# A change to a kernel

A Trainium2 kernel in raw Bass. Each change is traced through the code before it is run; then its result is given, and at the end why.

## The inputs

From the reference program:

~~~python
kernel_name = 'mk_conv_attn_hybrid_d2_conv_nhwc1024_r4_ac42e3'
~~~

The reference program's inputs, by name, type and shape:

~~~text
x: float32 [16, 16, 16, 256]
L0_conv_t: float32 [16]
L0_conv_weights1: float32 [16, 16, 16, 2]
L0_conv_ke_weights: float32 [4, 8, 32]
L0_conv_ke_bias: float32 [1, 1, 32]
L1_attn_W_q: float32 [256, 256]
L1_attn_W_k: float32 [256, 256]
L1_attn_W_v: float32 [256, 256]
L1_attn_W_o: float32 [256, 256]
L1_ffn_router_w: float32 [256, 8]
L1_ffn_w_fc: float32 [8, 256, 1024]
L1_ffn_w_proj: float32 [8, 1024, 256]
~~~

## The kernel

This version passes the check below. Parts that the changes do not touch are left out, as marked.

~~~python
from contextlib import ExitStack
import numpy as np
import concourse.bass as bass
from concourse import mybir
F32 = mybir.dt.float32
BF16 = mybir.dt.bfloat16
F32R = mybir.dt.float32r
I32 = mybir.dt.int32
ALU = mybir.AluOpType
ACT = mybir.ActivationFunctionType
AX_X = mybir.AxisListType.X
P = 128
B, HT, WI, D = 16, 16, 16, 256
TOK = B * HT * WI
SEQ = HT * WI
NT = TOK // P
DH = D // P
MODES = 16
MC = 2 * MODES
NG = WI * MC // P
HEADS, MIDCH = 4, 32
# ... lines 22 to 25 left out
E, DFF = 8, 1024
FC = DFF // P
PICKS = 2
PAIRS = B // 2
EARLY_PAIRS = PAIRS - 2
PT = NT // PAIRS
# ... lines 32 to 35 left out
ROW = D + E + 1
REGION = TOK + GS
LATE = 3
# ... lines 39 to 43 left out
TWO_PI = 2.0 * np.pi
PI_LOW = 3.1415925
def two_pi_parts():
    parts, rest = [], TWO_PI
# ... lines 48 to 53 left out
CONV_PARTS = (NG * WI * 2, NG * WI * 2, 3 * MC, DH * MC, P, 2)
# ... lines 55 to 58 left out
def constants():
# ... lines 60 to 73 left out
    half = MIDCH // 2
# ... lines 75 to 89 left out
def hybrid_block(nc, x_tok_d, x_ch_d, time_in_d, conv_in_d, w_in_d, attn_in_d, w_ffn_d, c_ident_d, c_idft_d, c_fill_d,
                 c_ids_d, c_numbers_d, out_d, slots_d):
    with ExitStack() as ctx:
# ... lines 93 to 113 left out
        def at(name, shape, dt=F32):
            return place("attention", name, shape, dt)
# ... lines 116 to 121 left out
        def sem(name):
            return ctx.enter_context(nc.semaphore(name))
# ... lines 124 to 134 left out
        mixr_w, mixi_w, masks, dft, group, bias = split(conv_in[:, :], CONV_PARTS)
# ... lines 136 to 138 left out
        idft = cv("idft", [MC, D])
        w_in = cv("w_in", [P, 4, DH, D])
# ... lines 141 to 165 left out
        x = at("x", [P, NT, D])
# ... lines 167 to 170 left out
        experts = experts.rearrange("p (n t e) -> p n t e", n=2, t=PT)
# ... lines 172 to 175 left out
        idft_parts = at("idft_parts", [3 * MC, D], F32R)
        ids = at("ids", [P, NT], I32)
        fill = place("sent", "fill", [P, 2, ROW])
        rows = place("sent", "rows", [P, NT, ROW])
        spec = at("spec", [MC, TOK])
        qk_w = at("qk_w", [P, DH, D])
        vo_w = at("vo_w", [P, DH, D])
# ... lines 183 to 188 stand in the diff
        g_t = at("g_t", [P, DH, SEQ])
        v_b = at("v_b", [P, 2, D])
        p_b = at("p_b", [P, 3 * P])
        p_t = at("p_t", [P, 3 * P])
        nmax = at("nmax", [P, 2])
        rsum = at("rsum", [P, 2])
        rinv = at("rinv", [P, 2])
        logits = at("logits", [P, PT, E])
        hot = at("hot", [P, PICKS, PT, E])
        cand = at("cand", [P, PT, E])
        rest = at("rest", [P, PT, E])
        best = at("best", [P, PICKS, PT])
        key = at("key", [P, PT])
        gap = at("gap", [P, PT])
        ratio = at("ratio", [P, PT])
        pick_w = at("pick_w", [P, PICKS, PT])
        part = at("part", [P, PICKS, PT, E])
        picked = at("picked", [P, PT, E])
        before = at("before", [P, PT, E])
        where = at("where", [P, PT, E])
        slot_f = at("slot_f", [P, PICKS, PT])
        slot = place("always", "slot", [P, PAIRS, PICKS, PT], I32)
# ... lines 211 to 219 left out
        w_ffn = place("weights", "w_ffn", [P, E, DH * DFF + FC * D])
# ... lines 221 to 223 left out
        pj_hi, pj_lo = (ff(n, [P, FC, D], F32R) for n in ("pj_hi", "pj_lo"))
        h_hi, h_lo = (ff(n, [P, FC, GS], F32R) for n in ("h_hi", "h_lo"))
        x_hi, x_lo = (ff(n, [P, DH, GS], F32R) for n in ("x_hi", "x_lo"))
        y = ff("y", [P, 2, D])
        psT1, psT2, psG, psV, psS, psP, psO, psI = banks = [ps(n) for n in (
            "psT1", "psT2", "psG", "psV", "psS", "psP", "psO", "psI")]
        ld_emb, ld_qkvo, ld_conv, ld_attn, ld_ident, ld_idft = (
            sem(n) for n in ("ld_emb", "ld_qkvo", "ld_conv", "ld_attn", "ld_ident", "ld_idft"))
        ld_x = [sem("ld_x_first"), sem("ld_x_rest")]
        ld_xc = [sem(f"ld_xc{c}") for c in range(CHUNKS)]
        emb_step, emb_ready, sin_ready, temb_mm, temb_step, temb_ready = (
            sem(n) for n in ("emb_step", "emb_ready", "sin_ready", "temb_mm", "temb_step", "temb_ready"))
        mix_built, wabs_step, wabs_ready, norm_mm, inv_step, inv_ready = (
            sem(n) for n in ("mix_built", "wabs_step", "wabs_ready", "norm_mm", "inv_step", "inv_ready"))
        qkvo_mm, qkvo_ready = sem("qkvo_mm"), sem("qkvo_ready")
        gn_step, gn_stats, gn_mm, gn_var, gn_sd, gn_rs, gn_done, gn_done_dve = (
            sem(n) for n in ("gn_step", "gn_stats", "gn_mm", "gn_var", "gn_sd", "gn_rs", "gn_done", "gn_done_dve"))
        dft_mm, z_ready, mix_mm, spec_ready = (sem(n) for n in ("dft_mm", "z_ready", "mix_mm", "spec_ready"))
# ... lines 242 to 249 stand in the diff
            sem(n) for n in ("mask_ready", "nmax_ready", "probs_ready", "pt_mm", "pt_ready", "pv_mm", "rinv_ready"))
        x2_ready, xn2_ready, t2_mm, xn2t_ready, r_mm, logits_ready = (
            sem(n) for n in ("x2_ready", "xn2_ready", "t2_mm", "xn2t_ready", "r_mm", "logits_ready"))
        power_ready = sem("power_ready")
        ld_route, ld_numbers, ids_ready, pick_step, ones_ready = (
            sem(n) for n in ("ld_route", "ld_numbers", "ids_ready", "pick_step", "ones_ready"))
        pool_passed, dve_passed, sp_passed, act_passed = (
            sem(n) for n in ("pool_passed", "dve_passed", "sp_passed", "act_passed"))
        top_step, gap_ready, ratio_ready, weights_ready, before_ready = (
            sem(n) for n in ("top_step", "gap_ready", "ratio_ready", "weights_ready", "before_ready"))
        where_mm, where_read, slot_step, slot_ready, x2_stored = (
            sem(n) for n in ("where_mm", "where_read", "slot_step", "slot_ready", "x2_stored"))
        scattered_early, scattered_ending = sem("scattered_early"), sem("scattered_ending")
        spec_lower = sem("spec_lower")
        wabs_summed, exp_loaded = sem("wabs_summed"), sem("exp_loaded")
        need_step, slots_complete, late_ready = sem("need_step"), sem("slots_complete"), sem("late_ready")
        rows_ready = sem("rows_ready")
        counts_mm, plan_step, plan_ready, filled_up, idle_stored = (
            sem(n) for n in ("counts_mm", "plan_step", "plan_ready", "filled_up", "idle_stored"))
        ld_w = sem("ld_w")
        xg_loaded, xg_t_mm, x_hi_ready, x_lo_ready, meta_read, up_mm, gelu_done, h_hi_ready, h_ready = (
            sem(n) for n in ("xg_loaded", "xg_t_mm", "x_hi_ready", "x_lo_ready", "meta_read", "up_mm", "gelu_done", "h_hi_ready", "h_ready"))
        fc_hi_ready, fc_lo_ready, pj_hi_ready, pj_lo_ready, down_mm, y_ready, id_ready, y_added = (
            sem(n) for n in ("fc_hi_ready", "fc_lo_ready", "pj_hi_ready", "pj_lo_ready", "down_mm", "y_ready", "id_ready", "y_added"))
# ... lines 274 to 276 left out
        def on(b):
            return not isinstance(b, int) or 0 <= b < B
        def later(b):
            return not isinstance(b, int) or b > 0
# ... lines 281 to 284 left out
        def slots_there(eng):
            eng.wait_ge(scattered_early, SENT * EARLY_PAIRS)
            eng.wait_ge(scattered_ending, SENT * (PAIRS - EARLY_PAIRS))
            eng.wait_ge(filled_up, 16 * E)
        def load_group(eng, g):
            at_row = eng.value_load(table[0:1, 1, bass.ds(g, 1)], min_val=0, max_val=IDLE_ROW)
            eng.dma_start(xg[:, :, :], slots_d[bass.ds(at_row, GS)].rearrange("(s p) r -> p s r", p=P)).then_inc(xg_loaded, 16)
# ... lines 292 to 296 left out
        SENT = 16 * PT * PICKS
        NORM_TILES = slice(0, 2), slice(2, 4)
        def ending(j):
            return j >= EARLY_PAIRS
        def counts_bank(j):
            return psG if ending(j) else psT2
        def g_on(g):
            return not isinstance(g, int) or 0 <= g < GROUPS
        def run_groups(eng, body):
            body(0, 0)
            pairs = (GROUPS - 2) // 2
            with eng.Fori(0, pairs) as i:
                body(i * 2 + 1, 1)
                body(i * 2 + 2, 0)
            for g in range(1 + 2 * pairs, GROUPS):
                body(g, g % 2)
        def on_pair(j):
# ... lines 314 to 320 stand in the diff
            sp.dma_start(time_in[:, :], time_in_d).then_inc(ld_emb, 16)
            sp.dma_start(conv_in[:, :], conv_in_d).then_inc(ld_conv, 16)
            for c in range(CHUNKS):
                n = TOK // CHUNKS
                sp.dma_start(xc[:, :, c * n:(c + 1) * n],
                             x_ch_d.rearrange("(h p) n -> p h n", p=P)[:, :, c * n:(c + 1) * n]).then_inc(ld_xc[c], 16)
# ... lines 327 to 330 left out
            for n, at in enumerate((slice(0, NT // 4), slice(NT // 4, NT))):
# ... lines 332 to 336 left out
            sp.dma_start(slots_d[IDLE_ROW:IDLE_ROW + GS].rearrange("(s p) r -> p s r", p=P), fill[:, :, :]).then_inc(idle_stored, 16)
            sp.dma_start(out_d[TOK:TOK + GS].rearrange("(s p) d -> p s d", p=P), fill[:, :, 0:D]).then_inc(x2_stored, 16)
# ... lines 339 to 344 left out
            with sp.Fori(0, B) as b:
                sp.wait_ge(x2_ready, b * 2 + 2)
                sp.dma_start(out_d[bass.ds(b * SEQ, SEQ)].rearrange("(s p) d -> p s d", p=P),
                             x[:, bass.ds(b * 2, 2), :]).then_inc(x2_stored, 16)
            sp.wait_ge(plan_ready, 2)
            for e in range(E):
                at_row = sp.value_load(tail[0:1, e:e + 1], min_val=e * REGION, max_val=e * REGION + TOK)
                sp.dma_start(slots_d[bass.ds(at_row, GS)].rearrange("(s p) r -> p s r", p=P),
# ... lines 353 to 370 left out
        def _(pool):
# ... lines 372 to 375 left out
            for src, dst, m in ((mixr_w, mix_r, 0), (mixi_w, mix_i, 1)):
                for g in range(NG):
                    nc.gpsimd.tensor_tensor(
                        dst[:, g], src[:, g].unsqueeze(2).broadcast_to([P, WI, MODES, 2]),
                        masks[:, m].rearrange("p (a x c) -> p a x c", a=1, c=2).broadcast_to([P, WI, MODES, 2]),
                        ALU.mult).then_inc(mix_built, 1)
            pool.wait_ge(wabs_summed, 1)
            nc.gpsimd.tensor_tensor(
                mix_abs[:, :], wabs_sum[:, :].rearrange("p (o x c) -> p o x c", x=1, c=1).broadcast_to([P, WI, MODES, 2]),
                masks[:, 2].rearrange("p (a x c) -> p a x c", a=1, c=2).broadcast_to([P, WI, MODES, 2]),
                ALU.mult).then_inc(mix_built, 1)
# ... lines 387 to 392 left out
            nc.gpsimd.tensor_tensor(idft_parts[MC:2 * MC, :], idft[:, :], idft_parts[0:MC, :].bitcast(F32),
                                    ALU.subtract).then_inc(idft_ready, 1)
# ... lines 395 to 397 left out
            def rsqrt(b, norm):
                t = NORM_TILES[norm]
                pool.wait_ge(var_ready[norm], b + 1)
                nc.gpsimd.tensor_tensor(rs[:, t], rs[:, t], power[:, t], ALU.pow).then_inc(rs_ready[norm], 1)
            def split_spec(b):
                this = spec[:, bass.ds(b * SEQ, SEQ)]
                pool.wait_ge(idft_mm, b)
                gate()
                nc.gpsimd.tensor_copy(spec_parts[0:MC, :], this).then_inc(spec_upper, 1)
                pool.wait_ge(spec_upper, b + 1)
                gate()
                nc.gpsimd.tensor_tensor(spec_parts[2 * MC:, :], this, spec_parts[0:MC, :].bitcast(F32),
# ... lines 410 to 440 stand in the diff
            run_attention(pool, pool_slot)
            def add(g):
                if later(g):
                    pool.wait_ge(y_added, g * 32)
                pool.wait_ge(meta_read, g * 2 + 2)
                gate()
                nc.gpsimd.tensor_copy(add_id[:, :], slot_id[:, bass.ds(g, 1), :]).then_inc(id_ready, 1)
# ... lines 448 to 450 left out
                for s in range(2):
                    nc.gpsimd.indirect_dma_start(
                        out_d, bass.IndirectOffsetOnAxis(ap=add_id[:, s:s + 1], axis=0), y[:, s, :], None,
                        compute_op=ALU.add).then_inc(y_added, 16)
            def proj_lower(g):
                e = pool.value_load(table[0:1, 0, bass.ds(g, 1)], min_val=0, max_val=E - 1)
                for a in range(2):
                    pool.wait_ge(pj_hi_ready, g * 2 + a + 1)
                    nc.gpsimd.tensor_tensor(
                        pj_lo[:, 4 * a:4 * a + 4, :],
                        w_ffn[:, bass.ds(e, 1), (2 + a) * DFF:(3 + a) * DFF].rearrange("p a (c d) -> p (a c) d", d=D),
                        pj_hi[:, 4 * a:4 * a + 4, :].bitcast(F32), ALU.subtract).then_inc(pj_lo_ready, 1)
# ... lines 463 to 473 left out
        def _(act):
# ... lines 475 to 480 left out
            for c in range(CHUNKS):
# ... lines 482 to 484 left out
                for n in range(CT if c < CHUNKS - 1 else CT // 2):
                    tile = gn_tile(c, n)
                    nc.scalar.activation(tile, tile, ACT.Identity, scale=grs[:, c, n:n + 1],
                                         bias=gnb[:, c, n:n + 1]).then_inc(gn_done, 1)
            act.wait_ge(temb_ready, 1)
            nc.scalar.activation(tpow[:, :], tabs[:, :], ACT.Exp, scale=-1.0).then_inc(exp_loaded, 1)
# ... lines 491 to 493 left out
            def copy(out, src, done, **kw):
                nc.scalar.activation(out, src, ACT.Copy, **kw).then_inc(done, 1)
            def normed_in(b):
                act.wait_ge(t1_mm, b + 1)
                if later(b):
                    act.wait_ge(s_mm, b)
                copy(xn_t[:, :, :], psT1[:, :], xnt_ready)
            def keys_in(b):
                act.wait_ge(g_mm, b + 1)
                copy(g_t[:, :, :], psG[:, :], gt_ready, scale=float(D) ** -0.5)
            def router_in(b):
                act.wait_ge(t2_mm, b + 1)
                if later(b):
                    act.wait_ge(r_mm, b)
                copy(xn2_t[:, :, :], psT2[:, :], xn2t_ready)
            def probs_out(b):
                act.wait_ge(pt_mm, b + 1)
                if later(b):
                    act.wait_ge(pv_mm, b)
                copy(p_t[:, :], psP[:, 0:3 * P], pt_ready)
            def values(b):
                act.wait_ge(v_mm, b + 1)
                if later(b):
                    act.wait_ge(pv_mm, b)
                copy(v_b[:, :, :], psV[:, :], v_ready)
            def pick_ratio(j):
                act.wait_ge(gap_ready, j + 1)
                if later(j):
                    act.wait_ge(weights_ready, j)
                nc.scalar.activation(ratio[:, :], gap[:, :], ACT.Exp).then_inc(ratio_ready, 1)
            def softmax(b):
                act.wait_ge(nmax_ready, b + 1)
                if later(b):
                    act.wait_ge(pt_mm, b)
                    act.wait_ge(rinv_ready, b)
                nc.scalar.activation(p_b[:, 0:P], psS[:, 0:P], ACT.Exp, bias=nmax[:, 0:1],
                                     accum_out=rsum[:, 0:1]).then_inc(probs_ready, 1)
                nc.scalar.activation(p_b[:, P:3 * P], psS[:, P:3 * P], ACT.Exp, bias=nmax[:, 1:2],
                                     accum_out=rsum[:, 1:2]).then_inc(probs_ready, 1)
# ... lines 533 to 555 stand in the diff
            def fc_upper(g, par):
                e = expert_of(g)
                landed = act.value_load(table[0:1, 2, bass.ds(g, 1)], min_val=16, max_val=16 * E)
                if not isinstance(g, int) or g > 1:
                    act.wait_ge(up_mm, g * 4 - 4)
                act.wait_ge(ld_w, landed)
                for a in range(DH):
                    copy(fc_hi[par][:, a, :], w_ffn[:, bass.ds(e, 1), a * DFF:(a + 1) * DFF].rearrange("p a f -> p (a f)"),
                         fc_hi_ready)
            def proj_upper(g, a):
                e = expert_of(g)
                if later(g):
                    act.wait_ge(down_mm, g * 2 + a - 1)
                copy(pj_hi[:, 4 * a:4 * a + 4, :],
                     w_ffn[:, bass.ds(e, 1), (2 + a) * DFF:(3 + a) * DFF].rearrange("p a (c d) -> p (a c) d", d=D),
                     pj_hi_ready)
            def x_upper(g):
                act.wait_ge(xg_t_mm, g + 1)
                if later(g):
# ... lines 575 to 579 left out
            def outputs(g):
                act.wait_ge(down_mm, g * 2 + 2)
                if later(g):
                    act.wait_ge(y_added, g * 32)
                for s, bank in enumerate((psP, psO)):
                    nc.scalar.activation(y[:, s, :], bank[:, 0:D], ACT.Copy,
                                         scale=slot_w[:, bass.ds(g, 1), s]).then_inc(y_ready, 1)
# ... lines 587 to 606 left out
            act.wait_ge(scattered_early, SENT * EARLY_PAIRS)
# ... lines 608 to 619 left out
        def _(dve):
# ... lines 621 to 639 left out
            v.scalar_tensor_tensor(a, a, angles[:, 1:2], near, ALU.mult, ALU.add).then_inc(emb_ready, 1)
            dve.wait_ge(ld_conv, 16)
            flat = mixr_w[:, :, :, :].rearrange("p g o c -> p (g o) c")
            v.tensor_tensor(sq[:, :, :], flat, flat, ALU.mult).then_inc(wabs_step, 1)
            dve.wait_ge(wabs_step, 1)
            v.tensor_tensor(wsq[:, :], sq[:, :, 0], sq[:, :, 1], ALU.add).then_inc(wabs_step, 1)
            def time_weights():
# ... lines 647 to 651 left out
                v.tensor_tensor(tsq[:, :, :], temb[:, :, :], temb[:, :, :], ALU.mult).then_inc(temb_step, 1)
# ... lines 653 to 664 left out
            def gn_moments(c):
# ... lines 666 to 669 left out
                gn_link(v.tensor_tensor(gsq[:, c, :], mean, mean, ALU.mult))
                v.tensor_tensor(var, var, gsq[:, c, :], ALU.add).then_inc(gn_stats, 1)
            def gn_variance(c):
                dve.wait_ge(gn_mm, c + 1)
                gn_link(v.tensor_copy(ggm[:, c, :, :], psO[:, 0:2 * CT]))
                gn_link(v.tensor_tensor(gsq[:, c, :], ggm[:, c, :, 0], ggm[:, c, :, 0], ALU.mult))
                gn_link(v.tensor_tensor(gvar[:, c, :], ggm[:, c, :, 1], gsq[:, c, :], ALU.subtract))
                v.tensor_scalar(gvar[:, c, :], gvar[:, c, :], GN_EPS, None, ALU.add).then_inc(gn_var, 1)
            def gn_scale(c):
                dve.wait_ge(gn_sd, c + 1)
                gn_link(v.reciprocal(grs[:, c, :], gsd[:, c, :]))
                v.scalar_tensor_tensor(gnb[:, c, :], ggm[:, c, :, 0], -1.0, grs[:, c, :], ALU.mult, ALU.mult).then_inc(gn_rs, 1)
# ... lines 682 to 698 left out
            for n in range(CT // 2, CT):
                tile = gn_tile(CHUNKS - 1, n)
                v.tensor_scalar(tile, tile, ggm[:, CHUNKS - 1, n, 0:1], grs[:, CHUNKS - 1, n:n + 1], ALU.subtract,
                                ALU.mult).then_inc(gn_done_dve, 1)
# ... lines 703 to 705 left out
            for g in range(NG):
                dve.wait_ge(dft_mm, g + 1)
                for z, c in ((zr, 0), (zi, 1)):
                    v.tensor_tensor(z[:, g, :, :], banks[g][:, 0:B * HT],
                                    temb[:, c:c + 1, :].broadcast_to([P, B, HT]), ALU.mult).then_inc(z_ready, 1)
            dve.wait_ge(inv_ready, 1)
            for o in range(WI):
# ... lines 713 to 716 left out
                v.tensor_tensor(spec[:, :].rearrange("p (b t o) -> p b t o", b=B, o=WI)[:, :, :, o],
                                banks[4 + og][quarter, 0:B * HT],
                                inv[quarter, og * HT:(og + 1) * HT].unsqueeze(1).broadcast_to([32, B, HT]),
                                ALU.mult).then_inc(spec_ready, 1)
            def tiles_of(b):
                return x[:, bass.ds(b * 2, 2), :]
            def conv_out(b):
                dve.wait_ge(idft_mm, b + 1)
                v.tensor_tensor(tiles_of(b), psI[:, :], tiles_of(b), ALU.add).then_inc(x1_ready, 1)
            def sums_inverse(b):
                dve.wait_ge(probs_ready, b * 2 + 2)
                v.reciprocal(rinv[:, :], rsum[:, :]).then_inc(rinv_ready, 1)
            def attn_out(b):
                dve.wait_ge(pv_mm, b + 1)
                dve.wait_ge(rinv_ready, b + 1)
                x_in = tiles_of(b)
                for s in range(2):
                    v.scalar_tensor_tensor(x_in[:, s, :], psO[:, s * D:(s + 1) * D], rinv[:, s:s + 1], x_in[:, s, :],
                                           ALU.mult, ALU.add).then_inc(x2_ready, 1)
# ... lines 736 to 752 stand in the diff
                    dve.wait_ge(probs_ready, b * 2)
                v.tensor_reduce(nmax[:, 0:1], psS[:, 0:P], AX_X, ALU.max, negate=True)
                v.tensor_reduce(nmax[:, 1:2], psS[:, P:3 * P], AX_X, ALU.max, negate=True).then_inc(nmax_ready, 1)
            def wide(a):
                return a.unsqueeze(2).broadcast_to([P, PT, E])
            def logits_in(b, half, where_too):
                dve.wait_ge(r_mm, b + 1)
# ... lines 760 to 775 stand in the diff
                    then(v.tensor_reduce(key[:, :], cand[:, :, :], AX_X, ALU.max))
# ... lines 777 to 783 stand in the diff
                assert count[0] == STEPS
            def count_picks(j):
                if later(j):
                    dve.wait_ge(where_mm, j)
                    v.tensor_tensor(before[:, 0], before[:, PT - 1], picked[:, PT - 1], ALU.add).then_inc(before_ready, 1)
                else:
                    v.memset(before[:, 0], 0.0).then_inc(before_ready, 1)
                dve.wait_ge(before_ready, j * (PT + 1) + 1)
                v.tensor_tensor(picked[:, :, :], hot[:, 0], hot[:, 1], ALU.add).then_inc(before_ready, 1)
                for t in range(1, PT):
                    dve.wait_ge(before_ready, j * (PT + 1) + t + 1)
                    v.tensor_tensor(before[:, t], before[:, t - 1], picked[:, t - 1], ALU.add).then_inc(before_ready, 1)
            def weigh(j):
                STEPS = 5
                count = [0]
                def then(ins):
                    count[0] += 1
                    ins.then_inc(pick_step, 1)
                    dve.wait_ge(pick_step, j * STEPS + count[0])
# ... lines 803 to 805 left out
                then(v.tensor_tensor(pick_w[:, 1, :], ratio[:, :], pick_w[:, 0, :], ALU.mult))
                v.tensor_tensor(part[:, 0], hot[:, 0], wide(pick_w[:, 0, :]), ALU.mult).then_inc(pick_step, 1)
                count[0] += 1
                then(v.tensor_tensor(part[:, 1], hot[:, 1], wide(pick_w[:, 1, :]), ALU.mult))
                assert count[0] == STEPS
                v.tensor_tensor(rows[:, j * PT:(j + 1) * PT, ROW_W:ROW_W + E], part[:, 0], part[:, 1], ALU.add).then_inc(weights_ready, 1)
                dve.wait_ge(weights_ready, j + 1)
            def find_slots(j):
                dve.wait_ge(where_mm, j + 1)
                v.tensor_tensor(where[:, :, :], counts_bank(j)[:, WHERE:WHERE + PT * E], experts[:, 1], ALU.add).then_inc(where_read, 1)
                dve.wait_ge(where_read, j + 1)
                for n in range(PICKS):
                    v.tensor_tensor(part[:, n], hot[:, n], where[:, :, :], ALU.mult).then_inc(slot_step, 1)
                dve.wait_ge(slot_step, j * 3 + 2)
                v.tensor_reduce(slot_f[:, :, :], part[:, :, :, :], AX_X, ALU.add).then_inc(slot_step, 1)
                dve.wait_ge(slot_step, j * 3 + 3)
                v.tensor_copy(slot[:, j], slot_f[:, :, :]).then_inc(slot_ready, 1)
            def need_of_first():
                v.tensor_scalar(need[:, :], where[:, 0, 0:1], float(GS), -1.0,
                                ALU.is_ge, ALU.mult).then_inc(need_step, 1)
                dve.wait_ge(need_step, 1)
# ... lines 827 to 856 stand in the diff
                    for s in range(2):
                        alone(x2_ready, k * 2 + s - 1)
# ... lines 859 to 880 stand in the diff
            dve.wait_ge(spec_upper, 1)
            v.tensor_tensor(spec_parts[2 * MC:, :], spec[:, 0:SEQ], spec_parts[0:MC, :].bitcast(F32),
                            ALU.subtract).then_inc(spec_lower, 1)
            dve.wait_ge(ld_x[0], 16)
            run_attention(dve, dve_slot)
            plan_steps = [0]
# ... lines 887 to 891 left out
            step(v.tensor_tensor(before[:, 0], before[:, PT - 1], picked[:, PT - 1], ALU.add))
# ... lines 893 to 898 left out
            step(v.tensor_scalar(n_groups, n_slots, 1.0 / GS, 127.5 / GS, ALU.mult, ALU.add))
            step(v.tensor_scalar(n_groups, n_groups, MAGIC, None, ALU.add))
            step(v.tensor_scalar(n_groups, n_groups, MAGIC, None, ALU.subtract))
            step(v.tensor_tensor_scan(ends, ones, n_groups, 0.0, ALU.mult, ALU.add))
# ... lines 903 to 905 left out
            step(v.tensor_tensor(past_end[:, :, :], past[:, :, :], all_ends, ALU.mult))
            step(v.tensor_reduce(plan[:, 0, :], past[:, :, :], AX_X, ALU.add))
            step(v.tensor_reduce(plan[:, 1, :], past_end[:, :, :], AX_X, ALU.max))
            step(v.tensor_tensor(plan[:, 1, :], numbers[:, :, 0], plan[:, 1, :], ALU.subtract))
            step(v.tensor_scalar(plan[:, 2, :], plan[:, 0, :], float(E), float(GS), ALU.is_lt, ALU.mult))
            step(v.tensor_tensor(plan[:, 1, :], plan[:, 1, :], plan[:, 2, :], ALU.mult))
            step(v.scalar_tensor_tensor(plan[:, 1, :], plan[:, 0, :], float(REGION), plan[:, 1, :], ALU.mult, ALU.add))
# ... lines 913 to 915 left out
            step(v.tensor_scalar(plan[:, 2, :], plan[:, 3, :], float(E - LATE), float(-E), ALU.is_ge, ALU.mult))
            step(v.scalar_tensor_tensor(plan[:, 2, :], plan[:, 3, :], float(LATE), plan[:, 2, :], ALU.add, ALU.add))
            step(v.tensor_copy(table[:, 0, :], plan[:, 2, :]))
            step(v.tensor_scalar(plan[:, 3, :], plan[:, 3, :], 16.0, 16.0, ALU.mult, ALU.add))
            v.tensor_copy(table[:, 2, :], plan[:, 3, :]).then_inc(plan_ready, 1)
            for n in range(LATE - 1):
                first = ends[:, E - LATE + n - 1:E - LATE + n]
                step(v.tensor_scalar(behind_f[:, n:n + 1], first, 1.0, float(LATE_BEHIND[n]), ALU.max, ALU.min))
            step(v.tensor_scalar(behind_f[:, :], behind_f[:, :], 16.0, None, ALU.mult))
            v.tensor_copy(late_need[:, :], behind_f[:, :]).then_inc(late_ready, 1)
            def expert_of(g):
                return dve.value_load(table[0:1, 0, bass.ds(g, 1)], min_val=0, max_val=E - 1)
            def lower(out, whole, upper, done):
                v.tensor_tensor(out, whole, upper.bitcast(F32), ALU.subtract).then_inc(done, 1)
            def fc_lower(g, par, e):
                for a in range(DH):
                    dve.wait_ge(fc_hi_ready, g * 2 + a + 1)
                    lower(fc_lo[par][:, a, :], w_ffn[:, bass.ds(e, 1), a * DFF:(a + 1) * DFF].rearrange("p a f -> p (a f)"),
# ... lines 934 to 943 left out
            def slot_meta(g):
                at = dve.value_load(table[0:1, 3, bass.ds(g, 1)], min_val=0, max_val=E - 1) + ROW_W
                alone(xg_loaded, g * 16 + 16)
                v.tensor_copy(slot_w[:, bass.ds(g, 1), :].rearrange("p a s -> p s a"), xg[:, :, bass.ds(at, 1)]).then_inc(meta_read, 1)
                v.tensor_copy(slot_id[:, bass.ds(g, 1), :].rearrange("p a s -> p s a"),
# ... lines 949 to 968 left out
        def _(pe):
# ... lines 970 to 973 left out
            mm(psT1[:, HT:2 * HT], temb_iw[:, :], emb[:, :], start=True, stop=True).then_inc(temb_mm, 1)
# ... lines 975 to 1027 left out
            def idft_of(b):
                pe.wait_ge(spec_upper_act, b + 1)
                pe.wait_ge(spec_lower, b + 1)
                if later(b):
                    pe.wait_ge(x1_ready, b)
                for s in range(2):
                    ins = mm(psI[:, s * D:(s + 1) * D], spec_parts[:, s * P:(s + 1) * P], idft_parts[:, :], start=True, stop=True)
                ins.then_inc(idft_mm, 1)
            def transposes(b, rows_in, bank, ready, done, bank_read, pairs_read=None):
                pe.wait_ge(ready, b * 2 + 2)
                if later(b):
                    pe.wait_ge(bank_read, b)
                if pairs_read is not None:
                    pe.wait_ge(where_read, pairs_read)
                for hh in range(DH):
                    for s in range(2):
                        ins = nc.tensor.transpose(bank[:, hh * SEQ + s * P:hh * SEQ + (s + 1) * P],
                                                  rows_in[:, s, hh * P:(hh + 1) * P], ident[:, :])
                ins.then_inc(done, 1)
            def query_keys(b):
                pe.wait_ge(xnt_ready, b + 1)
                if later(b):
# ... lines 1050 to 1055 left out
            def values(b):
                pe.wait_ge(xnt_ready, b + 1)
                if later(b):
                    pe.wait_ge(v_ready, b)
                for s in range(2):
                    for hh in range(DH):
                        ins = mm(psV[:, s * D:(s + 1) * D], xn_t[:, hh, s * P:(s + 1) * P], vo_w[:, hh, :],
                                 start=(hh == 0), stop=(hh == DH - 1))
                ins.then_inc(v_mm, 1)
            def route(b):
                pe.wait_ge(xn2t_ready, b + 1)
                for s in range(2):
                    for hh in range(DH):
                        ins = mm(psT2[:, s * E:(s + 1) * E], xn2_t[:, hh, s * P:(s + 1) * P],
                                 router[:, hh, :], start=(hh == 0), stop=(hh == DH - 1))
                ins.then_inc(r_mm, 1)
            def count_before(j):
                pe.wait_ge(before_ready, (j + 1) * (PT + 1))
                if ending(j):
                    pe.wait_ge(gt_ready, B)
                    pe.wait_ge(where_read, j)
                bank = counts_bank(j)[:, WHERE:WHERE + PT * E]
                mm(bank, counting[:, 0, :], picked[:, :, :], start=True, stop=False)
                mm(bank, counting[:, 1, :], before[:, :, :], start=False, stop=True).then_inc(where_mm, 1)
            def scores(b):
                pe.wait_ge(gt_ready, b + 1)
                if later(b):
                    pe.wait_ge(probs_ready, b * 2)
                for s in range(2):
                    block = psS[:, s * P:(2 * s + 1) * P]
                    q = [g_t[:, hh, s * P:(s + 1) * P] for hh in range(DH)]
                    keys = [xn_t[:, hh, 0:(s + 1) * P] for hh in range(DH)]
                    mm(block, q[0], keys[0], start=True, stop=False)
                    mm(block[:, s * P:(s + 1) * P], ident_16[:, :], causal_16[:, :], start=False, stop=False)
                    ins = mm(block, q[1], keys[1], start=False, stop=True)
                ins.then_inc(s_mm, 1)
            def probs_t(b):
                pe.wait_ge(probs_ready, b * 2 + 2)
                if later(b):
                    pe.wait_ge(pt_ready, b)
                for n in range(3):
                    ins = nc.tensor.transpose(psP[:, n * P:(n + 1) * P], p_b[:, n * P:(n + 1) * P], ident[:, :])
                ins.then_inc(pt_mm, 1)
            def attend(b):
                pe.wait_ge(pt_ready, b + 1)
                pe.wait_ge(v_ready, b + 1)
                if later(b):
                    pe.wait_ge(x2_ready, b * 2)
# ... lines 1104 to 1134 stand in the diff
            pe.wait_ge(mask_ready, 2)
            run_attention(pe, pe_slot)
            pe.wait_ge(plan_step, 1)
            pe.wait_ge(where_read, PAIRS)
            mm(psS[:, 0:E], counting[:, 1, :], before[:, 0], start=True, stop=True).then_inc(counts_mm, 1)
            def three(w_hi, w_lo, m_hi, m_lo):
                return (w_hi, m_hi), (w_hi, m_lo), (w_lo, m_hi)
            def x_transposes(g):
                pe.wait_ge(xg_loaded, g * 16 + 16)
                if later(g):
# ... lines 1145 to 1150 left out
            def up(g, par):
                pe.wait_ge(x_lo_ready, g + 1)
                pe.wait_ge(fc_lo_ready, g * 2 + 2)
                for f in range(FC):
                    c = f // 2
                    if f % 2 == 0 and later(g):
# ... lines 1157 to 1165 left out
            def down(g):
                if later(g):
                    pe.wait_ge(y_ready, g * 2)
                for f in range(FC):
# ... lines 1170 to 1173 left out
                    for s, bank in enumerate((psP, psO)):
                        for n, (w, m) in enumerate(three(h_hi, h_lo, pj_hi, pj_lo)):
                            ins = mm(bank[:, 0:D], w[:, f, s * P:(s + 1) * P], m[:, f, :],
# ... lines 1177 to 1186 left out
def laid_out(i):
    f = {n: np.asarray(a) for n, a in i.items()}
    flat = f["x"].reshape(TOK, D)
    w = f["L0_conv_weights1"]
    swapped = w[..., ::-1]
    mixr = np.stack([w, swapped], axis=3)
    mixi = np.stack([swapped, w], axis=3)
    def rows(a):
# ... lines 1195 to 1203 left out
    bias = np.broadcast_to(kb[None, :, None, :], (4, MODES, 2, 2)).reshape(P, 2)
    w_fc = f["L1_ffn_w_fc"].reshape(E, DH, P, DFF).transpose(0, 2, 1, 3).reshape(E, P, DH * DFF)
    w_proj = f["L1_ffn_w_proj"].reshape(E, FC, P, D).transpose(0, 2, 1, 3).reshape(E, P, FC * D)
    w_ffn = np.concatenate([w_fc, w_proj], axis=2)
# ... lines 1208 to 1232 left out
~~~

## The check

Each version is built for the chip and then run in the instruction-level simulator with its race detector on. The run must end, and the outputs must be finite and agree with the reference within bounds. A version can fail by a data race, a semaphore race, a deadlock, NaN or inf, wrong values, a read of memory that it has not written, or a refusal by the build. The simulator fills memory that was never written with NaN and refuses most reads of bytes that still belong to an earlier tile. The race detector takes semaphore waits and drains, with what follows from them, as order. Queue order serves between TensorE's matmuls and transposes, except in the row-tile case below; on another engine it does not order a compute instruction's write after an earlier compute instruction's read, whatever the distance. It also counts as data races, when nothing orders them, two engines on one PSUM bank and 32-partition quadrant, reads included; two matmuls from different row tiles of one tiling mode into one bank and quadrant; and two Pool instructions in which different Q7 cores both read or both write the same 16 partitions, the cores being counted from each operand's start partition. A wait on an engine's compute instruction covers its earlier compute instructions. Most reads of SBUF or PSUM bytes last written under another tensor's name are refused, padding included.

## Change 1, to the kernel above

~~~diff
--- before.py
+++ after.py
@@ -183,6 +183,7 @@
         st = at("st", [P, 4, 6])
         mv = at("mv", [P, 4, 2])
         rs = at("rs", [P, 4])
+        shift = at("shift", [P, 4])
         xn = at("xn", [P, 2, D])
         xn_t = at("xn_t", [P, DH, SEQ])
         xn2_t = at("xn2_t", [P, DH, SEQ])
@@ -242,8 +243,8 @@
         idft_step, idft_ready = sem("idft_step"), sem("idft_ready")
         spec_upper, spec_upper_act, idft_mm, x1_ready, xn_ready = (
             sem(n) for n in ("spec_upper", "spec_upper_act", "idft_mm", "x1_ready", "xn_ready"))
-        stats_ready, mv_ready, var_ready, rs_ready = (
-            [sem(f"{n}{norm}") for norm in (1, 2)] for n in ("stats_ready", "mv_ready", "var_ready", "rs_ready"))
+        stats_ready, mv_ready, var_ready, rs_ready, shift_ready = (
+            [sem(f"{n}{norm}") for norm in (1, 2)] for n in ("stats_ready", "mv_ready", "var_ready", "rs_ready", "shift_ready"))
         t1_mm, xnt_ready, g_mm, gt_ready, v_mm, v_ready, s_mm = (
             sem(n) for n in ("t1_mm", "xnt_ready", "g_mm", "gt_ready", "v_mm", "v_ready", "s_mm"))
         mask_ready, nmax_ready, probs_ready, pt_mm, pt_ready, pv_mm, rinv_ready = (
@@ -314,7 +315,7 @@
             return 0 <= j < PAIRS
         def run_attention(eng, body):
             for k in range(-1, B + 6):
-                body(k, k % 2, (k - 4) // 2)
+                body(k)
         block = ctx.enter_context(nc.Block())
         @block.sync
         def _(sp):
@@ -410,31 +411,29 @@
                                         ALU.subtract).then_inc(spec_lower, 1)
                 pool.wait_ge(spec_lower, b + 1)
                 gate()
-            def scatter(b, s):
+            def scatter(b, s, n):
                 j, t = b // 2, 2 * b + s
                 pool.wait_ge(xn2_ready, t + 1)
                 pool.wait_ge(weights_ready, j + 1)
                 pool.wait_ge(slot_ready, j + 1)
                 gate()
-                done = scattered_ending if ending(j) else scattered_early
-                for n in range(PICKS):
-                    nc.gpsimd.indirect_dma_start(
-                        slots_d, bass.IndirectOffsetOnAxis(ap=slot[:, j, n, t % PT:t % PT + 1], axis=0), rows[:, t, :],
-                        None).then_inc(done, 16)
-            def pool_slot(k, odd, j):
-                first = k == -1
-                if first:
+                nc.gpsimd.indirect_dma_start(
+                    slots_d, bass.IndirectOffsetOnAxis(ap=slot[:, j, n, t % PT:t % PT + 1], axis=0), rows[:, t, :],
+                    None).then_inc(scattered_ending if ending(j) else scattered_early, 16)
+            def pool_slot(k):
+                if on(k + 2):
                     split_spec(k + 2)
                 if on(k + 1):
                     rsqrt(k + 1, 0)
-                if on(k + 2) and not first:
-                    split_spec(k + 2)
                 if on(k - 6):
-                    scatter(k - 6, 1)
+                    scatter(k - 6, 1, 0)
+                    scatter(k - 6, 1, 1)
+                if on(k - 5):
+                    scatter(k - 5, 0, 0)
                 if on(k - 1):
                     rsqrt(k - 1, 1)
                 if on(k - 5):
-                    scatter(k - 5, 0)
+                    scatter(k - 5, 0, 1)
             pool.wait_ge(ld_route, 16 * 2)
             nc.gpsimd.tensor_copy(rows[:, :, ROW_ID].bitcast(I32), ids[:, :]).then_inc(ids_ready, 1)
             pool.wait_ge(ids_ready, 1)
@@ -533,23 +532,39 @@
             def upper_spec(b):
                 act.wait_ge(idft_mm, b)
                 copy(spec_parts[MC:2 * MC, :], spec[:, bass.ds(b * SEQ, SEQ)], spec_upper_act)
-            def act_slot(k, odd, j):
+            def normalise(b, norm, out, ready):
+                act.wait_ge(shift_ready[norm], b + 1)
+                x_in = x[:, b * 2:b * 2 + 2, :]
+                for s in range(2):
+                    n = NORM_TILES[norm].start + s
+                    nc.scalar.activation(out[:, s, 0:D], x_in[:, s, :], ACT.Identity, scale=rs[:, n:n + 1],
+                                         bias=shift[:, n:n + 1]).then_inc(ready, 1)
+            def normalise_in(b):
+                if later(b):
+                    act.wait_ge(t1_mm, b)
+                normalise(b, 0, xn, xn_ready)
+            def act_slot(k):
+                odd, j = k % 2, (k - 4) // 2
+                if on(k - 1):
+                    softmax(k - 1)
                 if odd and on_pair(j):
                     pick_ratio(j)
-                if on(k):
-                    normed_in(k)
-                if on(k - 1):
-                    softmax(k - 1)
                 if on(k - 2):
-                    router_in(k - 2)
-                if on(k - 1):
-                    probs_out(k - 1)
+                    normalise(k - 2, 1, rows[:, 2 * k - 4:2 * k - 2, :], xn2_ready)
                 if on(k):
                     keys_in(k)
                 if on(k + 2):
                     upper_spec(k + 2)
+                if on(k - 1):
+                    probs_out(k - 1)
+                if on(k + 1):
+                    normalise_in(k + 1)
                 if on(k):
                     values(k)
+                if on(k - 2):
+                    router_in(k - 2)
+                if on(k + 1):
+                    normed_in(k + 1)
             run_attention(act, act_slot)
             def expert_of(g):
                 return act.value_load(table[0:1, 0, bass.ds(g, 1)], min_val=0, max_val=E - 1)
@@ -736,17 +751,17 @@
             def variances(b, norm):
                 t = NORM_TILES[norm]
                 alone(stats_ready[norm], b + 1)
+                if later(b):
+                    dve.wait_ge(xn_ready if norm == 0 else xn2_ready, b * 2)
                 for n in range(t.start, t.stop):
                     ins = v.bn_aggr(mv[:, n, :], st[:, n, :])
                 ins.then_inc(mv_ready[norm], 1)
                 dve.wait_ge(mv_ready[norm], b + 1)
                 v.tensor_scalar(rs[:, t], mv[:, t, 1], LN_EPS, None, ALU.add).then_inc(var_ready[norm], 1)
-            def normed(b, first, out, ready):
-                x_in = tiles_of(b)
-                for s in range(2):
-                    n = first + s
-                    v.tensor_scalar(out[:, s, 0:D], x_in[:, s, :], mv[:, n, 0:1], rs[:, n:n + 1],
-                                    ALU.subtract, ALU.mult).then_inc(ready, 1)
+            def shifts(b, norm):
+                t = NORM_TILES[norm]
+                dve.wait_ge(rs_ready[norm], b + 1)
+                v.scalar_tensor_tensor(shift[:, t], mv[:, t, 0], -1.0, rs[:, t], ALU.mult, ALU.mult).then_inc(shift_ready[norm], 1)
             def highest(b):
                 dve.wait_ge(s_mm, b + 1)
                 if later(b):
@@ -760,16 +775,16 @@
                 if where_too is not None:
                     dve.wait_ge(where_mm, where_too + 1)
                 v.tensor_copy(logits[:, 2 * half:2 * half + 2, :], psT2[:, 0:2 * E]).then_inc(logits_ready, 1)
-            def pick(j):
+            def pick(j, choices):
                 STEPS = 11
-                count = [0]
+                count = [0 if choices[0] == 0 else 6]
                 def then(ins):
                     count[0] += 1
                     ins.then_inc(top_step, 1)
                     dve.wait_ge(top_step, j * STEPS + count[0])
-                left = logits[:, :, :]
+                left = logits[:, :, :] if choices[0] == 0 else rest[:, :, :]
                 dve.wait_ge(logits_ready, j * 2 + 2)
-                for n in range(PICKS):
+                for n in choices:
                     then(v.tensor_reduce(best[:, n, :], left, AX_X, ALU.max))
                     then(v.tensor_tensor(cand[:, :, :], left, wide(best[:, n, :]), ALU.is_equal))
                     then(v.tensor_tensor(cand[:, :, :], cand[:, :, :], experts[:, 0], ALU.mult))
@@ -777,7 +792,9 @@
                     then(v.tensor_tensor(hot[:, n], cand[:, :, :], wide(key[:, :]), ALU.is_equal))
                     if n == 0:
                         then(v.scalar_tensor_tensor(rest[:, :, :], hot[:, 0], -3e38, left, ALU.mult, ALU.add))
-                        left = rest[:, :, :]
+                if choices[-1] == 0:
+                    assert count[0] == 6
+                    return
                 if later(j):
                     dve.wait_ge(ratio_ready, j)
                 v.tensor_tensor(gap[:, :], best[:, 1, :], best[:, 0, :], ALU.subtract).then_inc(gap_ready, 1)
@@ -827,30 +844,35 @@
                 v.tensor_scalar(need[:, :], need[:, :], 2.0, None, ALU.add).then_inc(need_step, 1)
                 dve.wait_ge(need_step, 2)
                 v.tensor_copy(first_need[:, :], need[:, :]).then_inc(need_step, 1)
-            def dve_slot(k, odd, j):
-                if isinstance(k, int) and (k + 1) * 2 == NT // 4:
+            def dve_slot(k):
+                odd, j = k % 2, (k - 4) // 2
+                if (k + 1) * 2 == NT // 4:
                     dve.wait_ge(ld_x[1], 16)
                 if on(k + 1):
                     conv_out(k + 1)
-                if on(k - 1):
-                    sums_inverse(k - 1)
-                if on(k + 1):
                     alone(x1_ready, k + 2)
                     x_in = tiles_of(k + 1)
                     for s in range(2):
                         ins = v.bn_stats(st[:, s, :], x_in[:, s, :])
                     ins.then_inc(stats_ready[0], 1)
                     variances(k + 1, 0)
+                if on(k - 1):
+                    sums_inverse(k - 1)
+                if on_pair(j):
+                    if odd:
+                        find_slots(j)
+                        if j == EARLY_PAIRS:
+                            need_of_first()
+                    else:
+                        pick(j, (0,))
+                if on(k + 1):
+                    shifts(k + 1, 0)
                 if on_pair(j):
                     if odd:
                         weigh(j)
                     else:
-                        pick(j)
-                if on(k + 1):
-                    dve.wait_ge(rs_ready[0], k + 2)
-                    if later(k + 1):
-                        dve.wait_ge(t1_mm, k + 1)
-                    normed(k + 1, 0, xn, xn_ready)
+                        pick(j, (1,))
+                        count_picks(j)
                 if on(k - 1):
                     attn_out(k - 1)
                     x_in = tiles_of(k - 1)
@@ -859,22 +881,12 @@
                         ins = v.bn_stats(st[:, 2 + s, :], x_in[:, s, :])
                     ins.then_inc(stats_ready[1], 1)
                     variances(k - 1, 1)
-                if ending(j) and odd and on_pair(j):
-                    find_slots(j)
-                    if j == EARLY_PAIRS:
-                        need_of_first()
-                if on(k - 2):
-                    logits_in(k - 2, odd, j if odd and on_pair(j) and not ending(j) else None)
-                if on_pair(j):
-                    if not odd:
-                        count_picks(j)
-                    elif not ending(j):
-                        find_slots(j)
-                if on(k - 1):
-                    dve.wait_ge(rs_ready[1], k)
-                    normed(k - 1, 2, rows[:, 2 * k - 2:2 * k, :], xn2_ready)
                 if on(k):
                     highest(k)
+                if on(k - 1):
+                    shifts(k - 1, 1)
+                if on(k - 2):
+                    logits_in(k - 2, odd, j if not odd and on_pair(j) and not ending(j) else None)
             dve.wait_ge(spec_ready, WI)
             v.tensor_copy(spec_parts[0:MC, :], spec[:, 0:SEQ]).then_inc(spec_upper, 1)
             v.tensor_copy(spec_parts[MC:2 * MC, :], spec[:, 0:SEQ]).then_inc(spec_upper_act, 1)
@@ -1104,31 +1116,32 @@
                 mm(psO[:, 0:D], p_t[:, 0:P], v_b[:, 0, :], start=True, stop=True)
                 mm(psO[:, D:2 * D], p_t[:, P:2 * P], v_b[:, 0, :], start=True, stop=False)
                 mm(psO[:, D:2 * D], p_t[:, 2 * P:3 * P], v_b[:, 1, :], start=False, stop=True).then_inc(pv_mm, 1)
-            def pe_slot(k, odd, j):
-                if isinstance(k, int) and k == 0:
+            def pe_slot(k):
+                odd, j = k % 2, (k - 4) // 2
+                if on(k + 1):
+                    idft_of(k + 1)
+                if k == -1:
                     fold(wv, wo_t, psP)
                     pe.wait_ge(qkvo_ready, 2)
-                if on(k):
-                    transposes(k, xn, psT1, xn_ready, t1_mm, xnt_ready)
-                if on(k + 1):
-                    idft_of(k + 1)
-                if odd and on_pair(j) and ending(j):
-                    count_before(j)
-                if on(k - 2):
-                    transposes(k - 2, rows[:, 2 * k - 4:2 * k - 2, :], psT2, xn2_ready, t2_mm, logits_ready, None if odd or not on_pair(j - 1) else j)
                 if on(k):
                     query_keys(k)
                 if on(k - 1):
                     probs_t(k - 1)
+                if on(k):
+                    values(k)
+                if on(k - 1):
+                    attend(k - 1)
+                if on(k - 2):
+                    transposes(k - 2, rows[:, 2 * k - 4:2 * k - 2, :], psT2, xn2_ready, t2_mm, logits_ready,
+                               min((k - 3) // 2, EARLY_PAIRS) if k >= 5 else None)
+                if on(k):
+                    scores(k)
+                if on(k + 1):
+                    transposes(k + 1, xn, psT1, xn_ready, t1_mm, xnt_ready)
                 if on(k - 2):
                     route(k - 2)
-                if odd and on_pair(j) and not ending(j):
+                if not odd and on_pair(j):
                     count_before(j)
-                if on(k - 1):
-                    attend(k - 1)
-                if on(k):
-                    values(k)
-                    scores(k)
             pe.wait_ge(ld_qkvo, 16)
             pe.wait_ge(spec_ready, 4)
             fold(wq, wk, psS)
~~~

### Trace

1. Hunks in order.
   - `shift` [P,4] is added: 16 bytes per partition.
   - A `shift_ready` semaphore pair is added.
   - Slot bodies take only `k`, with k from -1 to 21.
   - Pool: `scatter` is split per pick, and `split_spec` now precedes `rsqrt`.
   - ACT: both normalisations move here (`xn`, `rows`), and the slot is reordered.
   - DVE: `variances` gains a wait, and `shifts` replaces `normed`.
   - DVE: `pick` is split, `find_slots` moves early in odd slots, `logits_in` goes last, and `count_picks` stays in even slots.
   - PE: `transposes(k + 1)` into psT1 runs one slot ahead, the psP fold moves to k=-1, and `count_before` moves to even slots for psT2/psG.

2. Can `mv`, `rs` or `shift` be overwritten while they are still being read? For b=5, norm 0, DVE waits `xn_ready >= 10`, which is ACT's second activation of b=4. That activation followed `shift_ready[0] >= 5`, which in turn followed DVE's read of `mv`. The same wait therefore covers DVE's own write-after-read on `mv`. `rs` comes from Pool. DVE waits `rs_ready` before `shifts`, and ACT inherits that order through `shift_ready`. Norm 1 has the same shape with `xn2_ready`. All three are covered.

3. Operands. `ACT.Identity` with [P,1] `scale` and `bias` matches the Trainium skill's ScalarE page, `func(scale * in + bias)`. Each column of `shift` is -mean*rs, so the result is (x-mean)*rs up to rounding. `out[:, s, 0:D]` leaves the weight and id columns of `rows` alone.

4. Does ACT's read of x race with DVE's in-place `attn_out`? For b, `attn_out(b)` waits `pv_mm >= b+1`. `attend(b)` waits `pt_ready >= b+1`, which is ACT's `probs_out(b)` in slot b+1. `normalise_in(b)` was queued on ACT in slot b, so the wait covers it. The norm-1 read follows `shift_ready[1]`, after the x2 statistics. `xn` itself is rewritten only after `t1_mm >= b`.

5. First trip, k=-1.
   - PE runs `idft_of(0)`, which waits `spec_upper_act` 1. DVE raised it only after `spec_ready` reached WI, so psP is free for the fold.
   - PE then waits `qkvo_ready` 2. The evacuating lines are left out. The old order also had idft 0 first and then the fold, and no changed slot contains the evacuation.
   - DVE runs `conv_out(0)`, variances and shifts. Pool runs `split_spec(1)` after `idft_mm` 1, then `rsqrt(0,0)`.
   - ACT runs `upper_spec(1)`, `normalise_in(0)` and `normed_in(0)`. PE transposes 0 on `xn_ready` 2. No cycle appears.

6. A middle even slot, k=6, j=1.
   - PE: `query_keys(6)` has `xnt_ready` 7 from ACT slot 5. `probs_t(5)` needs `softmax(5)`, whose `nmax_ready` 6 came from DVE slot 5.
   - ACT: `normalise(4,1)` needs `shift_ready[1]` 5, the end of DVE slot 5. `keys_in(6)` needs `g_mm` 7, `upper_spec(8)` needs `idft_mm` 8 from `idft_of(7)`, and `probs_out(5)` needs `pt_mm` 6.
   - ACT: `normalise_in(7)` needs DVE `shifts(7,0)`, which precedes `attn_out(5)`. That DVE prefix needs only `idft_mm`, `xn_ready` 14 (ACT slot 5), softmax 5 and logits 4.
   - PE: `attend(5)`, then `transposes(4)` with `xn2_ready` 10 and `where_read` 1, then `scores(6)`, `transposes(7)`, `route(4)` and `count_before(1)`.
   - DVE: `variances(5,1)` waits `xn2_ready` 10, ACT's early item. `highest(6)` waits for scores, and `logits_in(4)` waits `where_mm` 2. `count_picks(1)` is earlier on DVE, so PE reaches that count. The cycle suspicion closes.

7. Odd slot k=7, j=1. `find_slots(1)` needs `where_mm` 2, already met. ACT's `pick_ratio(1)` needs `gap_ready` 2 from DVE slot 6 and `weights_ready` 1 from slot 5. `weigh(1)` follows `shifts`; its ratio wait is in left-out lines, but the ratio is issued before `normalise(5,1)`. Pool's `scatter(2,0,0)` needs weights and slots of j=1, both produced before DVE needs `rsqrt(6,1)`. Pool's preceding `rsqrt(8,0)` is what DVE needs before `weigh`. The order agrees.

8. psT2 conflicts. At slot 2j+4 PE writes counts after `route`, while DVE might read logits. `logits_in` waits `where_mm` j+1 for early pairs, and ACT's read ended before `route` through `xn2t_ready`. At slot 2j+5 DVE reads counts, and PE's transpose waits `where_read >= (k-3)//2 = j+1`. Values are k=5: 1, k=6: 1, k=7: 2, k=15: 6, k=17: 6 by the min. At k=4 no counts exist before the transpose. Pairs 6 and 7 use psG, after `gt_ready` 16, set by ACT in slot 15. The second one waits `where_read` 7. There is no bank overlap.

9. Other banks and WAR.
   - `transposes(k+1)` waits `xnt_ready` k+1 for psT1. `normed_in(k+1)` waits `s_mm` k+1, which covers PE's `values(k)`, `query_keys(k)` and `scores(k)` reads of `xn_t`.
   - `g_t`: `keys_in(k)` waits `g_mm`, queued after `scores(k-1)`.
   - `v_b`: ACT `values(k)` waits `pv_mm` k. psO: `attend` waits `x2_ready`.
   - `rinv`: rewritten after the `alone(x2_ready, ...)` waits of the previous slot.

10. Router data. `pick(j,(0,))` uses top_step 1 to 6. The second part starts at 6 and adds five, matching STEPS = 11. `rest` persists between them. Logits half 0 is overwritten only at slot end, after waited reads. `part` is shared by `find_slots` and the later `weigh`, and `slot_step` j*3+3 closes the last read first. `slot_f`'s read by the final copy is covered by `weigh`'s `pick_step` waits before the next pair. `hot` is rewritten after `weights_ready` is waited.

11. Last trips. `find_slots(7)` and `weigh(7)` are in slot 19. Scatters of b=15 run in slots 20 and 21, both in range. Each (b,s,n) appears once, so counts still equal SENT per pair. `scatter` waits `xn2_ready` t+1, incremented one per tile by ACT only. `gate()` is now called once per DMA instead of once per pair of DMAs, and its body is left out. Most of the phase-reuse waits are left out too; ACT's attention work remains ahead of its later queue items.

12. No fault follows from the printed lines. The riskiest new access is ACT reading `rs` and `shift` while DVE prepares the next block; `dve.wait_ge(xn_ready if norm == 0 else xn2_ready, b * 2)` closes it. Next is the psT2 sharing, closed by the `min((k - 3) // 2, EARLY_PAIRS)` wait and the even-slot `where_mm` wait. Remaining doubt lies in `gate`, the region reuse and rounding near routing ties. The forecast is a pass.

Verdict before the run: it passes the check (chance of passing: 85 in 100).

### Result

The version passed the check. It also gave the right result on a Trainium2 chip.

## Why change 1 passed

A near version failed with a data race:

~~~text
PsumBankConflict: PSUM bank conflict (core 0): DVE READ(psT2) and the earlier PE WRITE(psT2) both use PSUM bank 1, partitions 0-31, and nothing orders them: the earlier instruction is PE instruction #270 and engine DVE is only synchronized with PE instructions through #268.
Prior Instruction I-4533 :  PE Matmult out=[dt.float32@psT2_set+64:[[512, 128], [1, 32]]] in=[dt.float32@before_123_set:[[32, 128], [1, 32]], dt.float32@attn_in_87_set+384:[[592, 128], [1, 128]]] start_tensor_calc=False stop_tensor_calc=True tile_size=(128, 128) tile_position=(0, 0)  update:S[where_mm]++1
[cut]
~~~

From that version to this one:

~~~diff
--- before.py
+++ after.py
@@ -771,6 +771,8 @@
             def wide(a):
                 return a.unsqueeze(2).broadcast_to([P, PT, E])
-            def logits_in(b, half):
+            def logits_in(b, half, where_too):
                 dve.wait_ge(r_mm, b + 1)
+                if where_too is not None:
+                    dve.wait_ge(where_mm, where_too + 1)
                 v.tensor_copy(logits[:, 2 * half:2 * half + 2, :], psT2[:, 0:2 * E]).then_inc(logits_ready, 1)
             def pick(j, choices):
@@ -885,5 +887,5 @@
                     shifts(k - 1, 1)
                 if on(k - 2):
-                    logits_in(k - 2, odd)
+                    logits_in(k - 2, odd, j if not odd and on_pair(j) and not ending(j) else None)
             dve.wait_ge(spec_ready, WI)
             v.tensor_copy(spec_parts[0:MC, :], spec[:, 0:SEQ]).then_inc(spec_upper, 1)
~~~

The easiest place to break is psT2 in an even slot. PE issues `route(k - 2)`, which raises `r_mm`, and then `count_before(j)`, whose two matmuls write psT2 for an early pair. DVE ends the slot with `logits_in`, which reads the route result from the same bank. `r_mm` orders DVE only after the route matmuls. In the passing version `dve.wait_ge(where_mm, where_too + 1)` also holds the read until both count matmuls have finished.

The near version lacks that wait. Its message names a PE matmul of `before` that writes psT2 and raises `where_mm`, PE #270. DVE was synchronized only through #268, likely the last route matmul. The DVE read is likely the logits copy, since the message as printed gives it no instruction id. The rule comes from the message and the Trainium skill's PSUM page: two engines must not use one bank and quadrant at once, disjoint columns included.

In the kernel before the change, counts for early pairs followed `route` in odd slots, where `logits_in` already waited on `where_mm`. The change moves the counts to even slots and flips the condition to `not odd`. In the next odd slot, the `where_read` bound `min((k - 3) // 2, EARLY_PAIRS)` keeps PE's transpose behind `find_slots`.

The trace in hindsight. The forecast was right. Step 8 decided it: it set the `where_mm` wait against the count matmuls and the `where_read` bound against the transpose, and its values 1, 1, 2, 6, 6 recount correctly. Step 12 ranked psT2 only second.

Step 4 is false where it says "`normalise_in(b)` was queued on ACT in slot b". `normalise_in(k + 1)` runs in slot k, so it is slot b-1. The order it argues for still holds. Step 6 is also wrong to say that the DVE prefix up to `shifts(7,0)` needs "only" the waits it lists: `shifts` also waits `rs_ready[0]` 8 from Pool's `rsqrt(7,0)`. Pool issues that after `split_spec(8)`, which needs `idft_mm` 8, so no cycle follows.

Steps 5, 7 and 11 rested partly on left-out lines: the fold's evacuation, the ratio wait, `gate()` and the phase-reuse waits. The pass settles these for the simulator, and the chip gave the right result in a separate run. Step 12's doubt about routing ties is settled only for the inputs tested.

To carry over. When matmuls into a shared PSUM bank move to another pipeline slot, check that each other-engine read of that bank in the new slot is ordered before them or waits for them, as well as waiting for the matmul producing its own data, even at disjoint columns.
